# A change to a kernel

A Trainium2 kernel in raw Bass. Each change is traced through the code before it is run; then its result is given, and at the end why.

## The inputs

From the reference program:

~~~python
kernel_name = 'mk_gnn_ffn_d1_gnn_r8_f9ee32'
~~~

The reference program's inputs, by name, type and shape:

~~~text
x: float32 [6250, 256]
src: int32 [200000]
dst: int32 [200000]
edge_type_16: int32 [200000]
L0_gnn_relvectors: float32 [16, 256]
L0_gnn_w_ih: float32 [768, 256]
L0_gnn_w_hh: float32 [768, 256]
L0_gnn_b_ih: float32 [768]
L0_gnn_b_hh: float32 [768]
L0_ffn_Wg: float32 [256, 8]
L0_ffn_bg: float32 [8]
L0_ffn_W1: float32 [8, 256, 512]
L0_ffn_b1: float32 [8, 512]
L0_ffn_W2: float32 [8, 512, 256]
L0_ffn_b2: float32 [8, 256]
~~~

## The kernel

This version passes the check below. Parts that the changes do not touch are left out, as marked.

~~~python
from contextlib import ExitStack
from math import ceil, floor, sqrt
import numpy as np
import concourse.bass as bass
from concourse import mybir
F32 = mybir.dt.float32
BF16 = mybir.dt.bfloat16
F16 = mybir.dt.float16
F32R = mybir.dt.float32r
I32 = mybir.dt.int32
I16 = mybir.dt.int16
U8 = mybir.dt.uint8
# ... lines 13 to 16 left out
ds = bass.ds
N, D, E, R = 6250, 256, 200000, 16
NE, H = 8, 512
KT = D // 128
# ... lines 21 to 25 left out
CH = 128
GC = 4
GE = GC * CH
GROUPS = 392
RT = -(-GROUPS // 128)
WIN = 48
STEP_G = 2
SC = STEP_G * GC
# ... lines 34 to 40 stand in the diff
RING_G = RING_S * STEP_G
IDXR = 8
LEAD = 4
STEPS = GROUPS // STEP_G
HI = 49
# ... lines 46 to 51 stand in the diff
TILES = N // T
# ... lines 53 to 55 left out
LN_REST = N - 128 * LN_ROWS
XB = 4
# ... lines 58 to 74 stand in the diff
XR = 6
PADS = TB
WCH = 1024
# ... lines 78 to 100 stand in the diff
        if t >= BOUNDARY:
            row = GROUPS if t == TILES - 1 else min(GROUPS, ceil((E * sqrt(T * (t + 1) / N) + SLACK) / GE))
            at = max(at, row - HEAD)
        if t <= BOUNDARY:
            row = max(0, floor((E * sqrt(T * t / N) - SLACK) / GE))
# ... lines 106 to 109 left out
    while left:
        can = [t for t in left if ready[t] <= h]
        if can and (not begin or h >= begin[-1] + SPACE):
            tail = [t for t in can if t >= BOUNDARY]
            t = min(tail) if tail else max(can)
            order.append(t)
            begin.append(h)
            left.remove(t)
# ... lines 118 to 138 stand in the diff
        read = [t for t, h in zip(ORDER, BEGIN) if h < row - HEAD + 1 and t >= BOUNDARY]
# ... lines 140 to 153 stand in the diff
    tail = row >= HEAD
    per_row = [lo, hi, np.where(tail, WIN - 1, AW - 1), (row >= FOUR) & (row < TWO), (row < FOUR) | tail,
               np.where(tail, LIVE, 0), np.where(tail, RING0, 0)]
# ... lines 157 to 162 stand in the diff
    assert len(rows) == NROWC
    pad = np.zeros((128, 2, D + 1), np.int32)
    pad[:, :, D] = N + np.arange(128)[:, None] + 128 * np.arange(2)[None, :]
    assert cols.shape[1] == NCOL
    cols = np.concatenate([cols, np.tile(rows, (128, 1)), pad.reshape(128, -1).view(np.float32)], axis=1)
    return ident, ramp, np.ascontiguousarray(cols), np.concatenate([iota, tri], axis=1)
def gnn_ffn_kernel(nc, x, src, dst, etype, rel, w_ih, w_hh, b_ih, b_hh, Wg, bg, W1, b1, W2, b2,
                   c_ident, c_ramp, c_cols, c_half, out):
# ... lines 171 to 176 stand in the diff
        def sb(name, shape, dt=F32):
            return ctx.enter_context(nc.sbuf_tensor(name, shape, dt))
        def sem(name):
# ... lines 180 to 191 stand in the diff
        wg = sb("wg", [128, KT, NE])
        wg3 = sb("wg3", [128, KT, PARTS, NE], BF16)
# ... lines 194 to 209 left out
        zero = sb("zero", [128, 1])
# ... lines 211 to 217 stand in the diff
        flag = sb("flag", [1, 1], I32)
# ... lines 219 to 230 left out
        with ExitStack() as third:
# ... lines 232 to 248 left out
            tab = late("tab", [1, 2 * BLOCKS + NE], I32)
# ... lines 250 to 270 left out
        hs = sb("hs", [128, HI, PD], F16)
        amat = sb("amat", [128, 2, HIS, 128], F16)
# ... lines 273 to 300 left out
        tone = sb("tone", [128, 2, SC, R], F16)
        slo_i = sb("slo_i", [128, HEAD * GC], I16)
# ... lines 303 to 308 stand in the diff
        whh_l = sb("whh_l", [128, KT, 3 * D], F32R)
        pads = c_cols[:, NCOL + NROWC:].rearrange("p (j q) -> p j q", j=2)
# ... lines 311 to 313 left out
        P = [ctx.enter_context(nc.psum_tensor(f"P{b}", [128, 512], F32)) for b in range(8)]
        names = """
            s_const s_ones s_pads s_wnat s_weights s_rel s_ln_var s_ln_std s_ln_coef s_ln_h s_part1 s_rest1 s_natf
# ... lines 317 to 323 stand in the diff
            x2h_ready x2l_ready scores_done mask_ready ranks_done slots_ready
# ... lines 325 to 329 left out
        (s_const, s_ones, s_pads, s_wnat, s_weights, s_rel, s_ln_var, s_ln_std, s_ln_coef, s_ln_h, s_part1, s_rest1, s_natf,
# ... lines 331 to 337 stand in the diff
         x2h_ready, x2l_ready, scores_done, mask_ready, ranks_done, slots_ready,
# ... lines 339 to 345 left out
        gathered = [sem(f"gathered{r}") for r in range(RING_G)]
# ... lines 347 to 367 left out
        def _(sp):
# ... lines 369 to 404 left out
            for c in range(LN_CH + 1):
# ... lines 406 to 408 left out
                if c < LN_CH:
                    rows_ = h_dram[c * LN_J * 128:(c + 1) * LN_J * 128, :].rearrange("(j p) q -> p j q", p=128)
                    sp.dma_start(rows_, hs[:, c * LN_J:(c + 1) * LN_J, :]).then_inc(s_hst[c], 16)
                else:
                    sp.dma_start(h_dram[128 * LN_ROWS:N, :], hs[0:LN_REST, HI - 1, :]).then_inc(s_hst[c], 16)
                if c == 3:
                    sp.wait_ge(s_base, 1)
# ... lines 416 to 429 stand in the diff
            sp.dma_start(out_dram[N:N + PADS, :].rearrange("(j p) d -> p j d", p=128), pads[:, :, 0:D]).then_inc(s_init, 16)
# ... lines 431 to 446 left out
            for i in range(TILES):
# ... lines 448 to 464 left out
                if 0 <= job < WJOBS:
                    sp.wait_ge(w_low, job + 1)
                    half = (job // NE) * 2 * WCH
                    sp.dma_start(w_dram[job % NE][:, half:half + 2 * WCH],
                                 parts[:, :, :].rearrange("p a n -> p (a n)")).then_inc(w_stored, 16)
                if i + 1 < TILES:
                    sp.wait_ge(x2n_ready, i + 1)
# ... lines 472 to 478 stand in the diff
            sp.dma_start(b2bc[:, :, :].rearrange("p e d -> p (e d)"),
                         b2.rearrange("e d -> (e d)").rearrange("(a n) -> a n", a=1).to_broadcast([128, NE * D])).then_inc(late_loaded, 16)
            for n in range(2):
                sp.wait_ge(scattered[n], 64 * ((TILES + 1 - n) // 2))
            sp.wait_ge(pads_written, 16 * NE)
            sp.wait_ge(s_init, 32)
            sp.wait_ge(x_stored, 16 * TILES)
# ... lines 486 to 496 left out
        def _(pool):
# ... lines 498 to 523 left out
            def fast():
                done = 0
                for n in range(NS):
                    pool.wait_ge(idx_ready, n + 1)
                    for g in range(STEP_G):
# ... lines 529 to 535 stand in the diff
                    scatter(i)
            def general():
                for b in range(BANDS):
                    with pool.Fori(0, STEPS // RING_S) as q:
                        pool.wait_ge(g_idx, q + (b * (STEPS // RING_S) + 1))
# ... lines 541 to 556 left out
        def _(act):
# ... lines 558 to 591 left out
            def move_counts(n):
                act.wait_ge(counts_done, n + 1)
                nc.scalar.activation(cts[:, :], P[0][0:R, 256:256 + STEP_G * WIN], ACT.Copy).then_inc(cts_ready, 1)
            def move_group(g):
                b, at = divmod(g, BATCH)
# ... lines 597 to 604 stand in the diff
                    act.wait_ge(gru_ready, i)
                nc.scalar.activation(h_h[:, :, :].rearrange("p k t -> p (k t)"), P[6][:, 0:KT * T], ACT.Copy, scale=DOWN).then_inc(hT_ready, 1)
# ... lines 607 to 618 left out
            def gate_z(i):
                act.wait_ge(z_done, i + 1)
                for m in range(KT):
                    ins = nc.scalar.activation(zT[:, m, :], P[6][:, m * T:(m + 1) * T], ACT.Tanh, bias=half_rz[:, 2 + m:3 + m], scale=0.5)
                ins.then_inc(z_ready, 1)
            def gate_n(i):
                act.wait_ge(pre_n, i + 1)
                for m in range(KT):
                    ins = nc.scalar.activation(rT[:, m, :], oT[:, m, :], ACT.Tanh, bias=bihc[:, 4 + m:5 + m])
                ins.then_inc(n_ready, 1)
# ... lines 629 to 634 left out
            def high_weights(job):
# ... lines 636 to 640 left out
                nc.scalar.activation(parts[:, 0, :], raw[:, :], ACT.Copy, scale=(s1_up, s2_up)[job // NE]).then_inc(w_high, 1)
            def fast():
                act.wait_ge(s_small, 1)
                move_counts(0)
                for h in range(ENDS):
# ... lines 646 to 669 stand in the diff
                act.wait_ge(s_small, 1)
                for b in range(BANDS):
                    with act.Fori(0, STEPS * BW) as v:
                        act.wait_ge(g_counts, v + (b * (STEPS * BW) + 1))
                        nc.scalar.activation(cts[:, :], P[0][0:R, 256:256 + STEP_G * WIN], ACT.Copy).then_inc(g_cts, 1)
                    for i in range(b * BT, b * BT + BT):
# ... lines 676 to 680 left out
                        gate_n(i)
                        gate_z(i)
# ... lines 683 to 688 stand in the diff
                    act.wait_ge(l1_done, 2 * (b - 1))
                nc.scalar.activation(xh[:, b % 2, :, :].rearrange("p k t -> p (k t)"), P[5][:, :], ACT.Copy).then_inc(xh_ready, 1)
# ... lines 691 to 712 left out
        def _(dve):
            count = [0]
            def link(ins):
                count[0] += 1
                ins.then_inc(dve_chain, 1)
                dve.wait_ge(dve_chain, count[0])
# ... lines 719 to 791 left out
            def small_weights():
# ... lines 793 to 813 left out
                link(nc.vector.tensor_copy(bias[:, :], P[1][:, 0:44]))
# ... lines 815 to 821 stand in the diff
            between = {0: edge_windows, 1: bases, 3: targets}
# ... lines 823 to 831 left out
            def lay_indices(n):
                col = (HEAD + STEP_G * n) * GC
                nc.vector.tensor_copy(idx[:, n % IDXR, :], src_t[:, col:col + SC]).then_inc(idx_ready, 1)
            def build(n):
                col = (HEAD + STEP_G * n) * GC
                nc.vector.tensor_tensor(onehot[:, n % 2, :, :],
                                        dst_t[:, col:col + SC].unsqueeze(2).to_broadcast([128, SC, WIN]),
                                        ramp[:, 0:WIN].unsqueeze(1).to_broadcast([128, SC, WIN]), ALU.is_equal)
# ... lines 840 to 859 stand in the diff
                    last = max(g for g in range(len(GROUPED)) if HEAD // 2 - 1 - GROUPED[g][0] // 2 <= pair - 2)
                    dve.wait_ge(a_group, last + 1)
# ... lines 862 to 864 left out
                nc.vector.tensor_tensor(tone[:, pair % 2, :, :],
                                        typ_t[:, col:col + SC].unsqueeze(2).to_broadcast([128, SC, R]),
                                        ramp[:, WIN:WIN + R].unsqueeze(1).to_broadcast([128, SC, R]), ALU.is_equal).then_inc(a_windows, 1)
# ... lines 868 to 892 stand in the diff
                    dve.wait_ge(in_done, i)
                sums = acc[:, :, at:at + T]
                link(nc.vector.tensor_scalar(red_h[:, :, :], sums, DOWN, None, ALU.mult))
                nc.vector.scalar_tensor_tensor(red_l[:, :, :], sums, DOWN, red_h[:, :, :], ALU.mult, ALU.subtract).then_inc(red_ready, 1)
                if clear:
# ... lines 898 to 905 stand in the diff
                    link(nc.vector.tensor_tensor(first, over, first, ALU.add))
# ... lines 907 to 915 left out
            def add_rhn(i):
                dve.wait_ge(r_ready, i + 1)
                dve.wait_ge(hn_ready, i + 1)
                nc.vector.scalar_tensor_tensor(oT[:, :, :], rT[:, :, :], 1.0, oT[:, :, :], ALU.add, ALU.mult).then_inc(rhn_ready, 1)
            def add_in(i):
                dve.wait_ge(rhn_ready, i + 1)
                dve.wait_ge(in_done, i + 1)
                flat_o = oT[:, :, :].rearrange("p m t -> p (m t)")
                nc.vector.scalar_tensor_tensor(flat_o, flat_o, 0.5, P[7][:, 0:KT * T], ALU.mult, ALU.add).then_inc(pre_n, 1)
            def blend(i):
                dve.wait_ge(n_ready, i + 1)
                link(nc.vector.tensor_tensor(oT[:, :, :], h_h[:, :, :], rT[:, :, :], ALU.subtract))
                link(nc.vector.tensor_tensor(oT[:, :, :], oT[:, :, :], h_l[:, :, :], ALU.add))
                dve.wait_ge(z_ready, i + 1)
                link(nc.vector.scalar_tensor_tensor(oT[:, :, :], zT[:, :, :], 1.0, oT[:, :, :], ALU.add, ALU.mult))
                nc.vector.scalar_tensor_tensor(oT[:, :, :], oT[:, :, :], 0.5, rT[:, :, :], ALU.mult, ALU.add).then_inc(gru_ready, 1)
# ... lines 932 to 976 left out
            def number(i):
                dve.wait_ge(ranks_done, i + 1)
                got = P[5][0:SUB, 64:64 + 3 * NE].rearrange("p (j e) -> p j e", j=3)
                link(nc.vector.tensor_tensor(pos[:, :, :], got[:, 0:2, :], carry[0:SUB, :].unsqueeze(1).to_broadcast([SUB, 2, NE]), ALU.add))
                nc.vector.tensor_tensor(carry[0:SUB, :], got[:, 2, :], carry[0:SUB, :], ALU.add)
                link(nc.vector.tensor_tensor(prod[:, :, :, :], m12[:, :, :, :], pos[:, :, :].unsqueeze(1).to_broadcast([SUB, 2, 2, NE]), ALU.mult))
                link(nc.vector.tensor_reduce(slot_f[:, :], prod[:, :, :, :].rearrange("p c j e -> p (c j) e"), AX, ALU.add))
                nc.vector.tensor_copy(slots[:, i % 2, :], slot_f[:, :]).then_inc(slots_ready, 1)
# ... lines 985 to 1013 left out
            def low_weights(job):
                dve.wait_ge(w_high, job + 1)
                nc.vector.scalar_tensor_tensor(parts[:, 1, :], raw[:, :], (s1_up, s2_up)[job // NE], parts[:, 0, :],
                                               ALU.mult, ALU.subtract).then_inc(w_low, 1)
            before_paths = count[0]
            def fast():
# ... lines 1020 to 1023 left out
# ... lines 1024 to 1065 stand in the diff
                        weight_tops()
                    if h == WJOBS + 2:
# ... lines 1068 to 1070 left out
            def general():
# ... lines 1072 to 1079 left out
                for b in range(BANDS):
                    with dve.Fori(0, STEPS // RING_S) as q:
# ... lines 1082 to 1084 left out
                        with dve.Fori(0, RING_S) as r:
# ... lines 1086 to 1089 left out
                            with dve.Fori(0, BW) as w:
# ... lines 1091 to 1093 left out
                                nc.vector.tensor_tensor(onehot[:, 0, :, :],
                                                        dst_t[:, ds(s * SC, SC)].unsqueeze(2).to_broadcast([128, SC, WIN]),
                                                        ramp_w[:, :].unsqueeze(1).to_broadcast([128, SC, WIN]), ALU.is_equal).then_inc(g_onehot, 1)
                                dve.wait_ge(g_onehot, v + 1)
                                nc.vector.tensor_scalar_add(ramp_w[:, :], ramp_w[:, :], float(WIN)).then_inc(g_ramp, 1)
                                dve.wait_ge(g_agg, v + 1)
                                win = acc[:, :, ds(w * WIN, WIN)]
# ... lines 1101 to 1107 stand in the diff
                            nc.vector.tensor_scalar_add(ramp_w[:, :], ramp_w[:, :], -float(BW * WIN)).then_inc(g_ramp, 1)
                    dve.wait_ge(g_ramp, (b + 1) * STEPS * (BW + 1) + b + 1)
# ... lines 1110 to 1131 left out
            def tables():
# ... lines 1133 to 1147 left out
                of, before, live, rest, row, which = [brow[:, n, :] for n in range(6)]
# ... lines 1149 to 1194 left out
        def _(pe):
# ... lines 1196 to 1224 left out
            nc.tensor.transpose(P[1][:, 0:44], bias_rows[:, :], ident[0:44, 0:44]).then_inc(s_bias, 1)
# ... lines 1226 to 1232 stand in the diff
                            nc.tensor.matmul(to, ring[:, r * STEP_G + g, j, at:at + 128], onehot[:, k, g * GC + j, :],
                                             start=(part == 0 and j == 0), stop=False)
                    for part in range(PARTS):
                        ins = nc.tensor.matmul(to, rels[:, part, f * 128:(f + 1) * 128], cts[:, g * WIN:(g + 1) * WIN],
                                               start=False, stop=(part == PARTS - 1))
                return ins
            def relation_counts(k):
                for g in range(STEP_G):
                    to = P[0][0:R, 256 + g * WIN:256 + (g + 1) * WIN]
                    for j in range(GC):
# ... lines 1243 to 1260 stand in the diff
                pair = HEAD // 2 - 1 - row // 2
                at = GC * (row % 2) + c
                to = P[2 + g % 2]
# ... lines 1264 to 1270 stand in the diff
                pe.wait_ge(a_windows, pair + 1)
                for n in range(k):
                    ins = nc.tensor.matmul(to[0:R, HI * AW:HIS * AW], tone[:, pair % 2, at + n, :],
# ... lines 1274 to 1295 stand in the diff
                    pe.wait_ge(z_ready, i)
# ... lines 1297 to 1303 left out
            def gate(to_bank, row, which):
                halves = {"h": ((whh_h, h_h), (whh_h, h_l), (whh_l, h_h)),
                          "x": ((wih_h, red_h), (wih_h, red_l), (wih_l, red_h))}
                for m in range(KT):
                    to = to_bank[:, m * T:(m + 1) * T]
# ... lines 1309 to 1324 left out
            def gate_z(i):
                pe.wait_ge(r_ready, i + 1)
                gate(P[6], D, "hx").then_inc(z_done, 1)
# ... lines 1328 to 1362 left out
            def weight_spread():
                pe.wait_ge(w_diag, 1)
# ... lines 1365 to 1402 stand in the diff
                        weight_spread()
                    if h == max(PIECE_AT):
                        pe.wait_ge(a_cons, BATCHES)
# ... lines 1406 to 1453 left out
            def layer1(b):
# ... lines 1455 to 1457 left out
                for s in range(HS):
# ... lines 1459 to 1461 left out
                    to = P[2 + p % 3][:, (s % 2) * TB:(s % 2 + 1) * TB]
# ... lines 1463 to 1468 left out
            def layer2(b):
# ... lines 1470 to 1472 left out
                for j in range(2):
                    to = P[6 + b % 2][:, j * D:(j + 1) * D]
# ... lines 1475 to 1492 left out
def kernel(**inputs):
# ... lines 1494 to 1501 left out
    for name, a in named:
        arrays[f"in_{name}_dram"] = a
        args.append(nc.dram_tensor(f"in_{name}_dram", a.shape, _mybir.dt.from_np(a.dtype), kind="ExternalInput").ap())
# ... lines 1505 to 1508 left out
~~~

## The check

Each version is built for the chip and then run in the instruction-level simulator with its race detector on. The run must end, and the outputs must be finite and agree with the reference within bounds. A version can fail by a data race, a semaphore race, a deadlock, NaN or inf, wrong values, a read of memory that it has not written, or a refusal by the build. The simulator fills memory that was never written with NaN and refuses most reads of bytes that still belong to an earlier tile.

## Change 1, to the kernel above

~~~diff
--- before.py
+++ after.py
@@ -34,7 +34,7 @@
 PARTS = 3
 PD = 2 * D
 HEAD = 212
-FOUR = 76
+FOUR = 72
 TWO = 148
 NS = (GROUPS - HEAD) // STEP_G
 RING_S = 2
@@ -46,6 +46,7 @@
 HIS = HI + 1
 AW = 8
 BATCH = 128 // AW
+MERGE = 256
 BUFS = 8
 SUB = 125
 T = 2 * SUB
@@ -58,17 +59,14 @@
 HALVES = 2 * NS
 FREE_FROM = HALVES - 14
 SPACE = 6
+PIECES = 3
 SLACK = 2000
 BOUNDARY = int(N * (GE * HEAD / E) ** 2) // T
-HEADC = T * (BOUNDARY + 1) + AW
-LIVE = 4 * T
+LIVE = 3 * T
 LAPS = (N - 1) // LIVE
-RING0 = HEADC
-ACOLS = HEADC + LIVE + WIN
 BANDS = 5
 BT = TILES // BANDS
 BW = -(-BT * T // WIN)
-assert BW * WIN <= ACOLS and HEAD % 2 == 0
 TB = 256
 RS = 6528
 BLOCKS = (2 * N + NE * (TB - 1)) // TB
@@ -78,23 +76,31 @@
 WJOBS = 16
 def edge_groups():
     out = []
-    for q in range(HEAD // 2 - 1, -1, -1):
-        for row in (2 * q, 2 * q + 1):
-            k = 4 if row < FOUR else 2 if row < TWO else 1
-            out += [(row, c, k) for c in range(0, GC, k)]
+    for row in range(HEAD - 1, -1, -1):
+        k = 4 if row < FOUR else 2 if row < TWO else 1
+        out += [(row, c, k) for c in range(GC - k, -1, -k)]
     return out
 GROUPED = edge_groups()
-BATCHES = -(-len(GROUPED) // BATCH)
+BATCHES = len(GROUPED) // BATCH
+assert len(GROUPED) % BATCH == 0
+def node_at(edge):
+    return N * (min(max(edge, 0), E) / E) ** 2
+def merge_start(b):
+    return int(node_at(GE * GROUPED[(b + 1) * BATCH - 1][0] - SLACK))
+HEADC = max(T * (BOUNDARY + 1), max(merge_start(b) for b in range(BATCHES)) + MERGE)
+RING0 = HEADC
+ACOLS = HEADC + LIVE + WIN
+assert BW * WIN <= ACOLS and HEAD % 2 == 0
 def plan():
     cost = np.cumsum([k + 1.6 for _, _, k in GROUPED])
     half = [int((c - 1e-9) / cost[-1] * FREE_FROM) for c in cost]
     piece_at, added_at, nxt = {}, [], 0
     for b in range(BATCHES):
-        nxt = max(nxt, half[min(len(GROUPED), (b + 1) * BATCH) - 1] + 1)
-        for n in range(4):
+        nxt = max(nxt, half[(b + 1) * BATCH - 1] + 1)
+        for n in range(PIECES):
             piece_at[nxt + n] = (b, n)
-        nxt += 4
-        added_at.append(nxt)
+        nxt += PIECES
+        added_at.append(nxt + 2)
     ready = []
     for t in range(TILES):
         at = 0
@@ -118,21 +124,13 @@
         h += 1
     return half, piece_at, added_at, order, begin
 HALF_OF, PIECE_AT, ADDED_AT, ORDER, BEGIN = plan()
-ENDS = max(BEGIN[-1] + 11, HALVES + 1)
+ENDS = max(BEGIN[-1] + 12, HALVES + 2)
 FREE_TILE = min(i for i in range(TILES) if BEGIN[i] > ADDED_AT[-1])
 def groups_of(h):
     return [g for g in range(len(GROUPED)) if HALF_OF[g] == h]
 def stage_of(h, offset):
     return [i for i in range(TILES) if BEGIN[i] + offset == h]
-def base_place(g):
-    row, c, k = GROUPED[g]
-    if row >= TWO:
-        return 4 * (row - TWO) + c
-    if row >= FOUR:
-        return 4 * (HEAD - TWO) + 2 * (row - FOUR) + c // 2
-    return 4 * (HEAD - TWO) + 2 * (TWO - FOUR) + row
-BASES = 4 * (HEAD - TWO) + 2 * (TWO - FOUR) + FOUR + GROUPS - HEAD
-TAIL_BASE = BASES - (GROUPS - HEAD)
+ZONES = [(0, FOUR, 4), (FOUR, TWO, 2), (TWO, HEAD, 1)]
 def limits():
     lo, hi = np.zeros(RT * 128), np.full(RT * 128, 4.0 * N)
     for row in range(HEAD, GROUPS):
@@ -140,14 +138,17 @@
         lo[row] = T * (max(read) + 1) if read else T * BOUNDARY
         hi[row] = T * min([t for t in range(BOUNDARY, TILES) if t not in read], default=TILES) + LIVE - WIN
     for n, (row, _, _) in enumerate(GROUPED):
+        lo[row] = max(lo[row], merge_start(n // BATCH))
+        hi[row] = min(hi[row], merge_start(n // BATCH) + MERGE)
         read = [t for t, h in zip(ORDER, BEGIN) if h < ADDED_AT[n // BATCH] and t <= BOUNDARY]
         hi[row] = min(hi[row], T * min(read) if read else T * (BOUNDARY + 1))
     return lo, hi
-NCOL = 7 * RT + LAPS + 2
+NCOL = 7 * RT + LAPS + 2 + BATCHES
 NROWC = 128
 def shape_constants():
     ident = np.eye(128, dtype=np.float32)
-    ramp = np.tile(np.concatenate([np.arange(WIN), np.arange(R)]).astype(np.float32), (128, 1))
+    ramp = np.tile(np.concatenate([np.arange(WIN), np.arange(R), np.zeros(128)]).astype(np.float32), (128, 1))
+    ramp[:BATCH, WIN + R:] = np.arange(128)[None, :] // AW == np.arange(BATCH)[:, None]
     iota = np.tile(np.arange(HI * AW).astype(np.float16), (128, 1))
     row = np.arange(RT * 128)
     lo, hi = limits()
@@ -157,6 +158,8 @@
     cols = [np.asarray(v, np.float32).reshape(RT, 128).T for v in per_row]
     cols += [np.tile(np.float32(LIVE) * np.arange(1, LAPS + 1, dtype=np.float32), (128, 1))]
     cols += [(np.arange(128)[:, None] + SUB * np.arange(2)[None, :]).astype(np.float32)]
+    starts = np.array([merge_start(BATCHES - 1 - c) for c in range(BATCHES)])
+    cols += [(np.arange(128)[:, None] % AW - starts[None, :]).astype(np.float32)]
     cols = np.concatenate(cols, axis=1).astype(np.float32)
     tri = np.concatenate([np.triu(np.ones((128, 128)), 1), np.ones((128, 128))], axis=1).astype(np.float16)
     rows = np.concatenate([RS * np.arange(NE), np.tril(np.ones((NE, NE))).ravel(), np.arange(BLOCKS)]).astype(np.float32)
@@ -171,6 +174,7 @@
     h_dram = nc.dram_tensor("h_table", [N, PD], F16).ap()
     w_dram = nc.dram_tensor("w_parts", [NE, 128, 4 * WCH], F16).ap()
     base_dram = nc.dram_tensor("base_table", [RT * 128 * GC], I32).ap()
+    group_dram = nc.dram_tensor("group_bases", [len(GROUPED)], I32).ap()
     xs_dram = nc.dram_tensor("expert_rows", [NE * RS + TB, D + 1], F32).ap()
     out_dram = nc.dram_tensor("out_rows", [N + PADS, D], F32).ap()
     with ExitStack() as ctx:
@@ -180,12 +184,14 @@
             return ctx.enter_context(nc.semaphore(name))
         ident = sb("ident", [128, 128])
         ident16 = sb("ident16", [128, 128], F16)
-        ramp = sb("ramp", [128, WIN + R])
+        ramp = sb("ramp", [128, WIN + R + 128])
+        to_slots = ramp[0:BATCH, WIN + R:WIN + R + 128]
         iota = sb("iota", [128, HI * AW], F16)
         cols = sb("cols", [128, NCOL])
         lo_lim, hi_lim, w_less, is_two, is_four, lap_row, off_row = [cols[:, n * RT:(n + 1) * RT] for n in range(7)]
         laps = cols[:, 7 * RT:7 * RT + LAPS]
         tok = cols[:, 7 * RT + LAPS:7 * RT + LAPS + 2]
+        slot_less = cols[:, 7 * RT + LAPS + 2:NCOL]
         tri = sb("tri", [128, 256], F16)
         rowc = sb("rowc", [128, NROWC])
         rels = sb("rels", [R, PARTS, D], BF16)
@@ -211,7 +217,10 @@
         src_t = sb("src_t", [128, GROUPS * GC], I16)
         dst_t = sb("dst_t", [128, GROUPS * GC], I16)
         typ_t = sb("typ_t", [128, GROUPS * GC], U8)
-        base_i = sb("base_i", [1, BASES], I32)
+        base_i = sb("base_i", [1, GROUPS - HEAD], I32)
+        group_i = sb("group_i", [BATCH, BATCHES], I32)
+        group_f = sb("group_f", [BATCH, BATCHES])
+        slot_at = sb("slot_at", [128, BATCHES])
         place = sb("place", [128, RT, GC], I32)
         vsum = sb("vsum", [128, 1])
         ok = sb("ok", [128, 1])
@@ -303,6 +312,9 @@
         slo = sb("slo", [128, HEAD * GC])
         comb = sb("comb", [128, HEAD * GC])
         acc = sb("acc", [128, KT, ACOLS])
+        s_h = sb("s_h", [128, D], F32R)
+        s_l = sb("s_l", [128, D], F32R)
+        mergem = sb("mergem", [128, MERGE], F32R)
         wih_h = sb("wih_h", [128, KT, 3 * D], F32R)
         wih_l = sb("wih_l", [128, KT, 3 * D], F32R)
         whh_h = sb("whh_h", [128, KT, 3 * D], F32R)
@@ -317,7 +329,7 @@
             s_viol s_violb s_natd s_base s_based s_tr s_dst_out s_tr_out s_flag s_bias s_zero s_small s_init
             s_head
             idx_ready onehots counts_done cts_ready agg_done acc_added
-            a_ready a_used a_windows a_group a_moved a_cons a_added
+            a_ready a_used a_windows a_group a_moved a_cons a_high a_low a_merged a_added s_groups s_slots
             g_idx g_type g_onehot g_counts g_cts g_agg g_half g_added g_ramp
             h_loaded x_loaded x_stored h_trans hT_ready h_l_ready red_ready hn_done hn_ready r_done r_ready rhn_ready
             z_done z_ready in_done pre_n n_ready gru_ready gru_trans x1_ready var_ready std_ready x2n_ready x2_trans
@@ -331,7 +343,7 @@
          s_viol, s_violb, s_natd, s_base, s_based, s_tr, s_dst_out, s_tr_out, s_flag, s_bias, s_zero, s_small, s_init,
          s_head,
          idx_ready, onehots, counts_done, cts_ready, agg_done, acc_added,
-         a_ready, a_used, a_windows, a_group, a_moved, a_cons, a_added,
+         a_ready, a_used, a_windows, a_group, a_moved, a_cons, a_high, a_low, a_merged, a_added, s_groups, s_slots,
          g_idx, g_type, g_onehot, g_counts, g_cts, g_agg, g_half, g_added, g_ramp,
          h_loaded, x_loaded, x_stored, h_trans, hT_ready, h_l_ready, red_ready, hn_done, hn_ready, r_done, r_ready, rhn_ready,
          z_done, z_ready, in_done, pre_n, n_ready, gru_ready, gru_trans, x1_ready, var_ready, std_ready, x2n_ready, x2_trans,
@@ -416,14 +428,17 @@
                     sp.dma_start(base_dram.rearrange("(r p c) -> p r c", r=RT, p=128), place[:, :, :]).then_inc(s_based, 16)
             sp.dma_start(rel_raw, rel).then_inc(s_rel, 16)
             sp.wait_ge(s_based, 16)
-            b4 = base_dram.rearrange("(n c) -> n c", c=4)
-            b2_ = base_dram.rearrange("(n c) -> n c", c=2)
-            at = 4 * (HEAD - TWO)
-            sp.dma_start(base_i[0:1, 0:at], base_dram[4 * TWO:4 * HEAD].rearrange("(a n) -> a n", a=1)).then_inc(s_based, 16)
-            sp.dma_start(base_i[0:1, at:at + 2 * (TWO - FOUR)], b2_[2 * FOUR:2 * TWO, 0:1].rearrange("n c -> c n"), allow_slow_non_contiguous=True).then_inc(s_based, 16)
-            at += 2 * (TWO - FOUR)
-            sp.dma_start(base_i[0:1, at:at + FOUR], b4[0:FOUR, 0:1].rearrange("n c -> c n"), allow_slow_non_contiguous=True).then_inc(s_based, 16)
-            sp.dma_start(base_i[0:1, TAIL_BASE:BASES], b4[HEAD:GROUPS, 0:1].rearrange("n c -> c n"), allow_slow_non_contiguous=True).then_inc(s_based, 16)
+            at = 0
+            for first_row, end_row, k in ZONES:
+                n = (end_row - first_row) * GC // k
+                zone = base_dram[GC * first_row:GC * end_row].rearrange("(n k) -> n k", k=k)
+                sp.dma_start(group_dram[at:at + n].rearrange("(n k) -> n k", k=1), zone[:, 0:1],
+                             allow_slow_non_contiguous=True).then_inc(s_based, 16)
+                at += n
+            tail = base_dram.rearrange("(n k) -> n k", k=GC)[HEAD:GROUPS, 0:1]
+            sp.dma_start(base_i[0:1, :], tail.rearrange("n k -> k n"), allow_slow_non_contiguous=True).then_inc(s_groups, 16)
+            sp.wait_ge(s_based, 16 * 4)
+            sp.dma_start(group_i[:, :], group_dram.rearrange("(c g) -> g c", g=BATCH), allow_slow_non_contiguous=True).then_inc(s_groups, 16)
             table_whole(sp)
             sp.dma_start(xs_dram[NE * RS:NE * RS + TB, :].rearrange("(j p) q -> p j q", p=128),
                          pads).then_inc(s_init, 16)
@@ -472,7 +487,7 @@
                     sp.wait_ge(x_stored, 16 * (i + 1))
                     sp.dma_start(x1[:, :, :], node_rows(x, i + 1)).then_inc(x_loaded, 16)
             sp.wait_ge(tab_ready, 1)
-            for e in range(NE):
+            for e in range(0, NE, 2):
                 at = sp.value_load(tab[0:1, 2 * BLOCKS + e:2 * BLOCKS + e + 1], min_val=0, max_val=NE * RS - TB)
                 sp.dma_start(xs_dram[ds(at, TB), :].rearrange("(j p) q -> p j q", p=128),
                              pads).then_inc(pads_written, 16)
@@ -529,7 +544,7 @@
                         if n >= RING_S:
                             pool.wait_ge(agg_done, STEP_G * (n - RING_S) + g + 1)
                         gather((n % RING_S) * STEP_G + g, n % IDXR, g)
-                    while done < TILES and (BEGIN[done] + 10) // 2 + 2 <= n:
+                    while done < TILES and (BEGIN[done] + 11) // 2 + 2 <= n:
                         scatter(done)
                         done += 1
                 for i in range(done, TILES):
@@ -597,8 +612,14 @@
                 act.wait_ge(a_group, g + 1)
                 if at == 0 and b >= 2:
                     act.wait_ge(a_cons, b - 1)
-                nc.scalar.activation(amat[:, b % 2, :, at * AW:(at + 1) * AW],
+                s = BATCH - 1 - at
+                nc.scalar.activation(amat[:, b % 2, :, s * AW:(s + 1) * AW],
                                      P[2 + g % 2][:, 0:HIS * AW].rearrange("p (h w) -> p h w", w=AW), ACT.Copy).then_inc(a_moved, 1)
+            def high_sums(b):
+                act.wait_ge(a_cons, b + 1)
+                if b:
+                    act.wait_ge(a_merged, b)
+                nc.scalar.activation(s_h[:, :], P[1 + 3 * (b % 2)][:, 0:D], ACT.Copy).then_inc(a_high, 1)
             def copy_hT(i):
                 act.wait_ge(h_trans, i + 1)
                 if i:
@@ -646,24 +667,26 @@
                     n, s = divmod(h, 2)
                     for i in stage_of(h, 2):
                         bias_hn(i)
-                    for i in stage_of(h, 4):
-                        gate_n(i)
-                        gate_z(i)
-                    for i in stage_of(h, 6):
+                    for i in stage_of(h, 7):
                         root(i)
+                    if h + 2 in ADDED_AT:
+                        high_sums(ADDED_AT.index(h + 2))
                     mine = groups_of(h)
                     for g in mine[:len(mine) // 2]:
                         move_group(g)
-                    if s == 1 and n + 1 < NS:
-                        move_counts(n + 1)
                     for i in stage_of(h, 0):
                         copy_hT(i)
                     for i in stage_of(h, 2):
                         gate_r(i)
                         if 1 <= i <= WJOBS:
                             high_weights(i - 1)
-                    for i in stage_of(h, 7):
+                    for i in stage_of(h, 4):
+                        gate_z(i)
+                        gate_n(i)
+                    for i in stage_of(h, 8):
                         high_x2(i)
+                    if s == 1 and n + 1 < NS:
+                        move_counts(n + 1)
                     for g in mine[len(mine) // 2:]:
                         move_group(g)
             def general():
@@ -683,6 +706,10 @@
                         root(i)
                         high_x2(i)
             paths(act, fast, general)
+            act.wait_ge(tab_ready, 1)
+            for e in range(1, NE, 2):
+                at = act.value_load(tab[0:1, 2 * BLOCKS + e:2 * BLOCKS + e + 1], min_val=0, max_val=NE * RS - TB)
+                act.dma_start(xs_dram[ds(at, TB), :].rearrange("(j p) q -> p j q", p=128), pads).then_inc(pads_written, 16)
             def high_rows(b):
                 act.wait_ge(tx_done, b + 1)
                 if b >= 2:
@@ -815,7 +842,7 @@
                 link(nc.vector.tensor_tensor(half_rz[:, :], bihc[:, 0:4], bhhc[:, 0:4], ALU.add))
                 nc.vector.tensor_scalar(half_rz[:, :], half_rz[:, :], 0.5, None, ALU.mult).then_inc(s_small, 1)
                 dve.wait_ge(s_zero, 1)
-                dve.wait_ge(s_based, 16 * 5)
+                dve.wait_ge(s_groups, 32)
             statistics(0)
             statistics(1)
             coefficients(0)
@@ -840,20 +867,29 @@
                 nc.vector.tensor_tensor(onetype[:, n % 2, :, :],
                                         typ_t[:, col:col + SC].unsqueeze(2).to_broadcast([128, SC, R]),
                                         ramp[:, WIN:WIN + R].unsqueeze(1).to_broadcast([128, SC, R]), ALU.is_equal).then_inc(onehots, 1)
-            def add_sums(n, g):
-                at = dve.value_load(base_i[0:1, TAIL_BASE + STEP_G * n + g:TAIL_BASE + STEP_G * n + g + 1], min_val=RING0, max_val=RING0 + LIVE - 1)
-                dve.wait_ge(agg_done, STEP_G * n + g + 1)
-                if n or g:
-                    dve.wait_ge(acc_added, STEP_G * n + g)
-                w = acc[:, :, ds(at, WIN)]
-                got = P[g][:, 0:KT * WIN].rearrange("p (k n) -> p k n", k=KT)
-                nc.vector.tensor_tensor(w, got, w, ALU.add).then_inc(acc_added, 1)
+            places = {}
+            def find_places(n):
+                for g in range(STEP_G):
+                    m = STEP_G * n + g
+                    places[m] = dve.value_load(base_i[0:1, m:m + 1], min_val=RING0, max_val=RING0 + LIVE - 1)
+            def add_sums(n):
+                for g in range(STEP_G):
+                    m = STEP_G * n + g
+                    dve.wait_ge(agg_done, STEP_G * (n + 1))
+                    if m:
+                        dve.wait_ge(acc_added, m)
+                    w = acc[:, :, ds(places[m], WIN)]
+                    got = P[0][:, g * KT * WIN:(g + 1) * KT * WIN].rearrange("p (k n) -> p k n", k=KT)
+                    nc.vector.tensor_tensor(w, got, w, ALU.add).then_inc(acc_added, 1)
             def head_keys():
                 n = HEAD * GC
                 link(nc.vector.tensor_scalar(slo_i[:, :], src_t[:, 0:n], 127, None, ALU.bitwise_and))
                 nc.vector.tensor_copy(slo[:, :], slo_i[:, :])
                 link(nc.vector.tensor_tensor(comb[:, :], src_t[:, 0:n], slo_i[:, :], ALU.subtract))
                 link(nc.vector.scalar_tensor_tensor(comb[:, :], comb[:, :], AW / 128.0, dst_t[:, 0:n], ALU.mult, ALU.add))
+                nc.vector.tensor_copy(group_f[:, :], group_i[:, :]).then_inc(s_groups, 1)
+                dve.wait_ge(s_slots, 1)
+                link(nc.vector.tensor_tensor(slot_at[:, :], P[4][:, 0:BATCHES], slot_less, ALU.add))
             def head_windows(pair):
                 col = SC * (HEAD // 2 - 1 - pair)
                 if pair >= 2:
@@ -868,25 +904,31 @@
             def head_build(g):
                 row, c, k = GROUPED[g]
                 pair = HEAD // 2 - 1 - row // 2
-                if row % 2 == 0 and c == 0:
+                if row % 2 == 1 and c + k == GC:
                     head_windows(pair)
-                seq = SC * pair + GC * (row % 2) + c
+                seq = SC * pair + SC - GC * (row % 2) - c - k
                 for n in range(k):
                     if seq + n >= BUFS:
                         dve.wait_ge(a_used, seq + n - BUFS + 1)
                     col = row * GC + c + n
                     nc.vector.tensor_scalar(lone[:, (seq + n) % BUFS, :], iota[:, 0:128], slo[:, col:col + 1], None, ALU.is_equal)
                     nc.vector.tensor_scalar(cone[:, (seq + n) % BUFS, :], iota[:, :], comb[:, col:col + 1], None, ALU.is_equal).then_inc(a_ready, 1)
+            def low_sums(b):
+                if b:
+                    dve.wait_ge(a_merged, b)
+                nc.vector.tensor_scalar(mergem[:, :], iota[:, 0:MERGE], slot_at[:, BATCHES - 1 - b:BATCHES - b], None, ALU.is_equal)
+                dve.wait_ge(a_high, b + 1)
+                nc.vector.tensor_tensor(s_l[:, :], P[1 + 3 * (b % 2)][:, 0:D], s_h[:, :], ALU.subtract).then_inc(a_low, 1)
             def head_add(b):
-                dve.wait_ge(a_cons, b + 1)
-                for g in range(b * BATCH, min(len(GROUPED), (b + 1) * BATCH)):
-                    at = dve.value_load(base_i[0:1, base_place(g):base_place(g) + 1], min_val=0, max_val=HEADC - AW)
-                    if g:
-                        dve.wait_ge(a_added, g)
-                    w = acc[:, :, ds(at, AW)]
-                    s = g % BATCH
-                    got = P[4][:, 0:KT * 128].rearrange("p (k n) -> p k n", k=KT)[:, :, s * AW:(s + 1) * AW]
-                    nc.vector.tensor_tensor(w, got, w, ALU.add).then_inc(a_added, 1)
+                dve.wait_ge(a_merged, b + 1)
+                if b:
+                    dve.wait_ge(a_added, b)
+                begun = sum(h < ADDED_AT[b] for h in BEGIN)
+                if begun:
+                    dve.wait_ge(red_ready, begun)
+                w = acc[:, :, merge_start(b):merge_start(b) + MERGE]
+                got = P[1 + 3 * (b % 2)][:, :].rearrange("p (k n) -> p k n", k=KT)
+                nc.vector.tensor_tensor(w, got, w, ALU.add).then_inc(a_added, 1)
             def take_sums(i, at, clear):
                 if i:
                     dve.wait_ge(z_done, i)
@@ -898,8 +940,12 @@
                     dve.wait_ge(red_ready, i + 1)
                     link(nc.vector.memset(acc[:, :, clear:clear + T], 0.0))
             def fast_sums(i):
-                t = ORDER[i]
+                t, h = ORDER[i], BEGIN[i]
                 ring_at = in_tail(t)
+                if t >= BOUNDARY:
+                    dve.wait_ge(acc_added, STEP_G * min(NS, (h + 1) // 2))
+                if t <= BOUNDARY:
+                    dve.wait_ge(a_added, sum(at <= h for at in ADDED_AT))
                 if t >= BOUNDARY and ring_at == RING0:
                     over = acc[:, :, RING0 + LIVE:RING0 + LIVE + WIN]
                     first = acc[:, :, RING0:RING0 + WIN]
@@ -1024,42 +1070,45 @@
                 head_keys()
                 for h in range(ENDS):
                     n, s = divmod(h, 2)
-                    if 1 <= h <= HALVES:
-                        add_sums((h - 1) // 2, (h - 1) % 2)
                     if s == 0 and n < NS:
+                        find_places(n)
                         if n + 1 < NS:
                             build(n + 1)
                         if n + LEAD < NS:
                             lay_indices(n + LEAD)
+                    if s == 1 and n < NS:
+                        add_sums(n)
+                    if h in ADDED_AT:
+                        head_add(ADDED_AT.index(h))
                     mine = groups_of(h)
                     for i in stage_of(h, 1):
                         low_h(i)
-                    for i in stage_of(h, 3):
-                        add_rhn(i)
+                    for i in stage_of(h, 4):
+                        add_in(i)
+                        if 1 <= i <= WJOBS:
+                            low_weights(i - 1)
                     for g in mine[:len(mine) // 2]:
                         head_build(g)
                     for i in stage_of(h, 0):
                         fast_sums(i)
-                    for i in stage_of(h, 8):
+                    for i in stage_of(h, 5):
+                        blend(i)
+                    for i in stage_of(h, 9):
                         low_x2(i)
-                    for i in stage_of(h, 9):
+                    for i in stage_of(h, 10):
                         choose(i)
+                    for i in stage_of(h, 11):
+                        number(i)
                     for g in mine[len(mine) // 2:]:
                         head_build(g)
-                    if h in ADDED_AT:
-                        head_add(ADDED_AT.index(h))
+                    if h + 2 in ADDED_AT:
+                        low_sums(ADDED_AT.index(h + 2))
                     for i in stage_of(h, 3):
-                        add_in(i)
-                        if 1 <= i <= WJOBS:
-                            low_weights(i - 1)
-                    for i in stage_of(h, 4):
-                        blend(i)
-                    for i in stage_of(h, 5):
+                        add_rhn(i)
+                    for i in stage_of(h, 6):
                         residual(i)
-                    for i in stage_of(h, 6):
+                    for i in stage_of(h, 7):
                         second_norm(i, ORDER[i])
-                    for i in stage_of(h, 10):
-                        number(i)
                     if pass1_at(h) is not None:
                         weight_max(pass1_at(h))
                     if h == WJOBS + 1:
@@ -1101,7 +1150,7 @@
                                 for g in range(STEP_G):
                                     if g:
                                         dve.wait_ge(g_half, v + 1)
-                                    got = P[g][:, 0:KT * WIN].rearrange("p (k n) -> p k n", k=KT)
+                                    got = P[0][:, g * KT * WIN:(g + 1) * KT * WIN].rearrange("p (k n) -> p k n", k=KT)
                                     nc.vector.tensor_tensor(win, got, win, ALU.add).then_inc((g_half, g_added)[g], 1)
                                 dve.wait_ge(g_added, v + 1)
                             dve.wait_ge(g_ramp, (b * STEPS + s) * (BW + 1) + (b + BW + 1))
@@ -1226,7 +1275,7 @@
             pe.wait_ge(s_tr_out, q - RT)
             def products(r, k, g):
                 for f in range(KT):
-                    to = P[g][:, f * WIN:(f + 1) * WIN]
+                    to = P[0][:, (g * KT + f) * WIN:(g * KT + f + 1) * WIN]
                     for part in range(2):
                         at = part * D + f * 128
                         for j in range(GC):
@@ -1243,18 +1292,18 @@
                         ins = nc.tensor.matmul(to, onetype[:, k, g * GC + j, :],
                                                onehot[:, k, g * GC + j, :], start=(j == 0), stop=(j == GC - 1))
                 return ins
-            def sums(n, g):
-                if g == 0:
-                    pe.wait_ge(cts_ready, n + 1)
-                    if n:
-                        pe.wait_ge(acc_added, STEP_G * n)
+            def sums(n):
+                pe.wait_ge(cts_ready, n + 1)
+                if n:
+                    pe.wait_ge(acc_added, STEP_G * n)
                 r = n % RING_S
-                pe.wait_ge(gathered[r * STEP_G + g], 16 * GC * (n // RING_S + 1))
-                products(r, n % 2, g).then_inc(agg_done, 1)
+                for g in range(STEP_G):
+                    pe.wait_ge(gathered[r * STEP_G + g], 16 * GC * (n // RING_S + 1))
+                    products(r, n % 2, g).then_inc(agg_done, 1)
             def next_counts(n):
                 pe.wait_ge(onehots, n + 1)
                 if n:
-                    pe.wait_ge(acc_added, STEP_G * (n - 1) + 1)
+                    pe.wait_ge(acc_added, STEP_G * n)
                 relation_counts(n % 2).then_inc(counts_done, 1)
             def head_group(g):
                 row, c, k = GROUPED[g]
@@ -1264,7 +1313,7 @@
                 if g >= 2:
                     pe.wait_ge(a_moved, g - 1)
                 for n in range(k):
-                    seq = SC * pair + at + n
+                    seq = SC * pair + SC - at - k + n
                     pe.wait_ge(a_ready, seq + 1)
                     nc.tensor.matmul(to[:, 0:HI * AW], lone[:, seq % BUFS, :], cone[:, seq % BUFS, :],
                                      start=(n == 0), stop=(n == k - 1)).then_inc(a_used, 1)
@@ -1274,22 +1323,26 @@
                                            wone[:, pair % 2, at + n, :], start=(n == 0), stop=(n == k - 1))
                 ins.then_inc(a_group, 1)
             def head_piece(b, n):
-                f = n // 2
                 if n == 0:
-                    pe.wait_ge(a_moved, min(len(GROUPED), (b + 1) * BATCH))
-                    if b:
-                        pe.wait_ge(a_added, b * BATCH)
-                to = P[4][:, f * 128:(f + 1) * 128]
-                for hi in range(25 * (n % 2), 25 if n % 2 == 0 else HI):
+                    pe.wait_ge(a_moved, (b + 1) * BATCH)
+                    if b >= 2:
+                        pe.wait_ge(a_added, b - 1)
+                to = P[1 + 3 * (b % 2)][:, 0:D]
+                for hi in range(n * 17, min(HI, (n + 1) * 17)):
                     for part in range(2):
-                        at = part * D + f * 128
-                        nc.tensor.matmul(to, hs[:, hi, at:at + 128], amat[:, b % 2, hi, :], start=(hi == 0 and part == 0), stop=False)
-                if n % 2:
+                        nc.tensor.matmul(to, amat[:, b % 2, hi, :], hs[:, hi, part * D:(part + 1) * D],
+                                         start=(hi == 0 and part == 0), stop=False)
+                if n == PIECES - 1:
                     for part in range(PARTS):
-                        ins = nc.tensor.matmul(to, rels[:, part, f * 128:(f + 1) * 128], amat[0:R, b % 2, HI, :],
-                                               start=False, stop=(part == PARTS - 1))
-                    if f:
-                        ins.then_inc(a_cons, 1)
+                        ins = nc.tensor.matmul(to, amat[0:R, b % 2, HI, :], rels[:, part, :], start=False, stop=(part == PARTS - 1))
+                    ins.then_inc(a_cons, 1)
+            def merge(b):
+                pe.wait_ge(a_low, b + 1)
+                for f in range(KT):
+                    to = P[1 + 3 * (b % 2)][:, f * MERGE:(f + 1) * MERGE]
+                    nc.tensor.matmul(to, s_h[:, f * 128:(f + 1) * 128], mergem[:, :], start=True, stop=False)
+                    ins = nc.tensor.matmul(to, s_l[:, f * 128:(f + 1) * 128], mergem[:, :], start=False, stop=True)
+                ins.then_inc(a_merged, 1)
             def transpose_h(i):
                 pe.wait_ge(h_loaded, 16 * (i + 1))
                 if i:
@@ -1365,38 +1418,42 @@
                 nc.tensor.matmul(P[5][:, 0:3], ones3[:, :], wdiag[:, :], start=True, stop=True).then_inc(w_spread, 1)
             def fast():
                 pe.wait_ge(s_small, 1)
+                pe.wait_ge(s_groups, 33)
+                nc.tensor.matmul(P[4][:, 0:BATCHES], to_slots, group_f[:, :], start=True, stop=True).then_inc(s_slots, 1)
                 next_counts(0)
                 for h in range(ENDS):
                     n, s = divmod(h, 2)
-                    if n < NS:
-                        sums(n, s)
-                        if s == 1 and n + 1 < NS:
-                            next_counts(n + 1)
+                    if s == 0 and n < NS:
+                        sums(n)
                     for i in stage_of(h, 0):
                         transpose_h(i)
                     for i in stage_of(h, 2):
                         gate_r(i)
                     for i in stage_of(h, 3):
                         gate_in(i)
-                    for i in stage_of(h, 5):
+                    for i in stage_of(h, 6):
                         transpose_gru(i)
-                    for i in stage_of(h, 7):
+                    for i in stage_of(h, 8):
                         transpose_x2(i)
                     mine = groups_of(h)
                     for g in mine[:len(mine) // 2]:
                         head_group(g)
+                    if s == 1 and n + 1 < NS:
+                        next_counts(n + 1)
                     for i in stage_of(h, 1):
                         gate_hn(i)
                     for i in stage_of(h, 3):
                         gate_z(i)
-                    for i in stage_of(h, 8):
+                    for i in stage_of(h, 9):
                         score(i)
                     if h in PIECE_AT:
                         head_piece(*PIECE_AT[h])
-                    for i in stage_of(h, 9):
+                    for i in stage_of(h, 10):
                         rank(i)
                     for g in mine[len(mine) // 2:]:
                         head_group(g)
+                    if h + 1 in ADDED_AT:
+                        merge(ADDED_AT.index(h + 1))
                     if h == WJOBS + 1:
                         weight_transpose()
                     if h == WJOBS + 2:
~~~

### Trace

1. Hunks in order.
- Constants: FOUR 76→72, MERGE=256, PIECES=3, LIVE=3T, ring moved.
- `edge_groups` now descends by row and by c. `merge_start` is new, `HEADC` is redefined, and ADDED_AT becomes last piece +3.
- `limits` gains merge bounds; `cols` and `ramp` gain columns.
- DRAM `group_dram`; SBUF `group_i`, `group_f`, `slot_at`, `s_h`, `s_l`, `mergem`; `base_i` shrinks.
- Semaphores a_high, a_low, a_merged, s_groups, s_slots.
- SP base DMAs rewritten; pads split between SP and ACT.
- Products move wholly to P[0]; head sums alternate P[1]/P[4] and go through a second matmul.
- The three loops are reordered and later stages move by one.

2. Counts. Rows 148..211 give 256 groups, 72..147 give 152, 0..71 give 72. The total is 480, so 30 batches with no remainder, and the assertion holds. With 76 the total would be 476.

3. Does 256 columns cover a batch? Batch 0 is rows 208..211, edges 106496..108544. `merge_start(0)` uses edge 104496, node 1706; edge 110544 gives node 1909. That is a span of 203, plus AW. A two-edge batch, rows 140..147, spans nodes 758..945. Rows 56..71 span 111..236. BOUNDARY is 1840//250=7, so HEADC=max(2000, 1962)=2000. `limits` also bounds each row's `dst` values by the merge range, so data outside it goes to the general path.

4. Slot order. `group_dram` holds the groups in ascending row and c, so GROUPED[g] is entry 479-g. `"(c g) -> g c"` puts it at g'=15-g%16, column 29-b. ACT writes slot `s = BATCH - 1 - at`, `starts` uses merge_start(BATCHES-1-c), and DVE takes column BATCHES-1-b. g=0: slot 15, column 29 on both sides. g=479: slot 0, column 0. They agree.

5. seq. First group is row 211, c=3, k=1: 8-4-3-1=0. Row 210, c=0 gives 7. With k=2, row odd, c=2: 0. PE computes `SC - at - k + n`, the same. `head_windows` fires at row odd and c+k==GC, which is the first group of every pair, since rows and c descend and HEAD is even.

6. Base loads. s_based reaches 16, then three zone DMAs take it to 64; SP waits 16*4 before reading `group_dram`. s_groups gets 32 from two DMAs and DVE waits for all 32. DVE's copy into `group_f` makes 33, and PE waits 33. No intermediate DMA value is trusted.

7. Slots matmul: `to_slots` is [16,128], `group_f` [16,30], both fp32, output P[4][:,0:30]. Does batch 1 overwrite P[4] before DVE reads it? `slot_at` is linked before any `head_build`, and `head_piece(1)` waits a_moved 32, which descends from those builds. Closed. P[1] was read by the bias copy before s_small. Setup users of P[4] are left out.

8. P[0]. Products fill columns 0..191, counts 256..351, one bank. A start clears the bank's written bits on the quadrants its output touches, so here no open group may be interrupted by another group's start: each (g,f) group is issued whole. Counts also wait `acc_added, STEP_G * n`, so DVE's earlier reads of the bank are done. `sums(n)` waits cts_ready n+1, so ACT has left the bank; DVE reads after agg_done 2(n+1). For n=0: counts, ACT copy, both products, two adds, then counts(1) after acc_added 2. n=89: agg_done 180, adds at h=179. No two engines meet there.

9. Onehot reuse: build(n+1) at h=2n follows add_sums(n-1) at h=2n-1, which waited agg_done 2n. The slot's last readers are done.

10. Head banks. Pieces for b=0 write P[1][:,0:256], 17+17+15 of 49. The fp16 pair `amat` (128 columns) and `hs` (256 columns) is legal, and the group's start occurs once. ACT waits a_cons b+1 and writes `s_h`; DVE waits a_high and writes `s_l`; PE waits a_low and then overwrites the bank. `mergem` is written just before `s_l` on DVE without its own increment. Vector work is a strict FIFO and a_low is attached to the later instruction, so its completion stands behind both writes. The two merge groups are sequential in one bank, 2×256 columns.

11. Reuse: b=2 pieces wait a_added 1; `s_h` waits a_merged b; `s_l` and `mergem` do too. Deadlock? With the last piece at X, high and low are at X+1, merge at X+2 and add at X+3. Pieces of b+2 start at X+4 or later. The add precedes them in half-step order. b=29 follows the same order.

12. `head_add` writes columns of tiles perhaps already read. `mergem` is zero there, and `dve.wait_ge(red_ready, begun)` orders the reads; the a_added wait orders overlapping adds.

13. Tail. Are rows present when a tile begins? At even h, rows up to h-1 are added; at odd h, h+1 rows. The wait 2*min(NS,(h+1)//2) equals these. `limits` still counts a tile with BEGIN==row as read, though an odd row is now added before it at the same h. Corruption would need base+47 at 250t+750 or beyond. Reading begins near 250t+250+125, plus up to six rows of about 32 nodes: 567, plus 48. The gap holds for sorted data of the drawn shape. LAPS=8, 6000≤6249, sufficient.

14. Stage order. ACT runs gate_z before gate_n. Does zT lose its guard against blend(i-1)? `copy_hT(i)` waited gru_ready i earlier on ACT, so no. gate_n(4) waits add_in(4), which waits gate_in(3) and add_rhn(3). blend 5, gru 6, residual 6, root 7, norm 7, x2 8, low 9, score 9, choose 10, rank 10, number 11 follow in order. ENDS is BEGIN+12. transpose_gru and transpose_x2 now share half-steps with the next tile's stages 0 and 2; their banks and waits are left out, so this stays a residual risk.

15. Pads: e even on SP, odd on ACT, 8×16=128, matching `16 * NE`. Both wait tab_ready. Regions lie in separate RS=6528 spans, and 6250+256 fits. HWDGE from ACT is legal.

16. Space. Added per partition: s_h, s_l, mergem 3072; ramp 512; cols 32×4=128; group tiles 360; total 4072. Removed: acc 2064, base_i (656-180)×4=1904; total 3968. The net is +104 bytes, and the whole total cannot be formed.

17. `find_places` loads two registers a half-step early; `base_i` is complete under s_groups 32, and each is used once before replacement.

18. Weighing. No printed line shows a fault. The riskiest new access is the merge overwriting the bank that ACT and DVE read, closed by `pe.wait_ge(a_low, b + 1)`. What remains is the hidden bank sharing after the stage shift and 104 bytes of space. The forecast is a pass.

Verdict before the run: it passes the check (chance of passing: 80 in 100).

### Result

The version passed the check. It also gave the right result on a Trainium2 chip.

## Why change 1 passed

A near version failed with a data race:

~~~text
RaceCondition: Single-core race (core 0)
READ(acc) without proper synchronization with prior op WRITE(acc) which is DVE instruction #418, but this READ is only synchronized with DVE instructions through #411.
Prior Instruction I-9437 : DVE TensorTensor wait:S[a_added]>=2 out=[dt.float32@acc_set+1575:[[5596, 128], [2798, 2], [1, 256]]] in=[dt.float32@P1_set:[[512, 128], [1, 512]], dt.float32@acc_set+1575:[[5596, 128], [2798, 2], [1, 256]]] op=AluOpType.add  update:S[a_added]++1
[cut]
~~~

From that version to this one:

~~~diff
--- before.py
+++ after.py
@@ -924,4 +924,7 @@
                 if b:
                     dve.wait_ge(a_added, b)
+                begun = sum(h < ADDED_AT[b] for h in BEGIN)
+                if begun:
+                    dve.wait_ge(red_ready, begun)
                 w = acc[:, :, merge_start(b):merge_start(b) + MERGE]
                 got = P[1 + 3 * (b % 2)][:, :].rearrange("p (k n) -> p k n", k=KT)
@@ -938,6 +941,10 @@
                     link(nc.vector.memset(acc[:, :, clear:clear + T], 0.0))
             def fast_sums(i):
-                t = ORDER[i]
+                t, h = ORDER[i], BEGIN[i]
                 ring_at = in_tail(t)
+                if t >= BOUNDARY:
+                    dve.wait_ge(acc_added, STEP_G * min(NS, (h + 1) // 2))
+                if t <= BOUNDARY:
+                    dve.wait_ge(a_added, sum(at <= h for at in ADDED_AT))
                 if t >= BOUNDARY and ring_at == RING0:
                     over = acc[:, :, RING0 + LIVE:RING0 + LIVE + WIN]
~~~

The easiest place to break is `acc`, where one Vector instruction's sums are read by a later one on the same engine. `head_add(b)` writes 256 columns and increments `a_added`; `fast_sums` reads tile columns with no other engine between. The line that keeps it right is `dve.wait_ge(a_added, sum(at <= h for at in ADDED_AT))`.

The near version lacked it. Its message names the prior write: `wait:S[a_added]>=2`, so b=2, bank P1, columns from 1575. Recounted, the sixteenth group of batch 2 is row 200, and 6250·(100400/200000)² gives 1575. Tiles 6 and 7 cover those columns; the reader is likely in `fast_sums`, though the message as printed does not name the pair's second instruction. The next `head_add` already waits on `a_added`, and the ring starts at 2000.

The same hunk adds the `acc_added` wait for ring columns. The other added wait, `dve.wait_ge(red_ready, begun)`, orders earlier tile reads before the new write; no run isolates either.

The deciding rule is in the message and a skill page: Vector program order and its automatic DRAIN do not make a same-engine read-after-write safe, so a wait or an explicit drain is needed.

The trace in hindsight. The forecast was right, but the deciding wait was never traced. Step 12 closes only write-after-read and add-after-add on `acc`; step 13 counts the `acc_added` wait for the ring. The `a_added` wait in `fast_sums`, which the near version failed without, is named nowhere.

Step 3 is false in "Rows 56..71 span 111..236" as a batch: 152 two-edge groups make 9.5 batches, so the mixed batch is rows 64..75, nodes 147..261, span about 114. It still fits 256.

Step 13's six rows and step 14's bank sharing rested on a guess and left-out lines; step 16's total could not be formed. The pass settles, for this version, the +104 bytes and the shifted stages. The other counts, 480 groups, 30 batches, 3072 and 3968 bytes, recount correctly.

To carry over. When per-window adds on the Vector engine are merged into one wide add, check every later Vector read of the same SBUF columns for a wait or an explicit drain that covers that add, and every earlier read for one before the add.
